# A change to a kernel

A Trainium2 kernel in raw Bass. Each change is traced through the code before it is run; then its result is given, and at the end why.

## The inputs

From the reference program:

~~~python
kernel_name = 'mk_perceiver_d2_seqx_r8_75a08e'
~~~

The reference program's inputs, by name, type and shape:

~~~text
x: float32 [8, 32, 256]
ctx_2048: float32 [8, 512, 256]
mask_BxS2_bk0: bool [8, 512]
L0_xattn_ln_w: float32 [256]
L0_xattn_ln_b: float32 [256]
L0_xattn_wq: float32 [2048, 256]
L0_xattn_wq_scale: float32 []
L0_xattn_q_in_scale: float32 [256]
L0_xattn_wqx: float32 [2048, 256]
L0_xattn_wqx_scale: float32 []
L0_xattn_qx_in_scale: float32 [256]
L0_xattn_wk: float32 [1024, 256]
L0_xattn_wk_scale: float32 []
L0_xattn_k_in_scale: float32 [256]
L0_xattn_wv: float32 [1024, 256]
L0_xattn_wv_scale: float32 []
L0_xattn_v_in_scale: float32 [256]
L0_xattn_w_kv_x: float32 [2048, 256]
L0_xattn_qln_w: float32 [128]
L0_xattn_qln_b: float32 [128]
L0_xattn_kln_w: float32 [128]
L0_xattn_kln_b: float32 [128]
L0_xattn_qxln_w: float32 [128]
L0_xattn_qxln_b: float32 [128]
L0_xattn_kxln_w: float32 [128]
L0_xattn_kxln_b: float32 [128]
L0_xattn_wproj: float32 [256, 4096]
L0_xattn_proj_w_scale: float32 []
L0_xattn_proj_in_scale: float32 []
L0_xattn_proj_smooth: float32 [4096]
L0_attn_Wxproj: float32 [129, 256]
L0_attn_Winproj: float32 [64, 256]
L0_attn_Woutproj: float32 [256, 64]
L0_attn_conv_w: float32 [256, 1, 4]
L0_attn_conv_b: float32 [256]
L0_attn_A_log: float32 [64]
L0_attn_D: float32 [256]
L0_ffn_Wr: float32 [256, 8]
L0_ffn_Wg: float32 [8, 256, 256]
L0_ffn_Wu: float32 [8, 256, 256]
L0_ffn_Wd: float32 [8, 256, 256]
L1_attn_Wq: float32 [256, 256]
L1_attn_Wk: float32 [256, 64]
L1_attn_Wv: float32 [256, 64]
L1_attn_Wo: float32 [256, 256]
L1_ffn_lut: float32 [16]
L1_ffn_gate_idx: int32 [688, 256]
L1_ffn_up_idx: int32 [688, 256]
L1_ffn_down_idx: int32 [256, 688]
~~~

## The kernel

This version passes the check below. Parts that the changes do not touch are left out, as marked.

~~~python
from contextlib import ExitStack
import concourse.bass as bass
from concourse import mybir
fp32 = mybir.dt.float32
fp32r = mybir.dt.float32r
bf16 = mybir.dt.bfloat16
u16 = mybir.dt.uint16
u8 = mybir.dt.uint8
i32 = mybir.dt.int32
ALU = mybir.AluOpType
ACT = mybir.ActivationFunctionType
AX = mybir.AxisListType.X
DS = bass.DynSlice
B, S, C, NK = 8, 32, 256, 512
T = B * S
TT, CT, KT = T // 128, C // 128, NK // 128
G, HPG, D = 8, 2, 128
NH = G * HPG
NCH = 6
VARIANT = [0, 0, 1, 3, 3, 2]
# ... lines 21 to 26 stand in the diff
LUTN = 16
NLUT = 3 * CT * IPAD
FP8_MAX = 448.0
# ... lines 30 to 38 left out
NVEC = _n
# ... lines 40 to 43 left out
NCONST = _n
FRONT, LOOP, TAIL, LATE = range(4)
WORDS = [
    ("consts", NCONST, FRONT, LATE), ("vec", NVEC, FRONT, LATE), ("small", 1008, FRONT, LATE),
    ("x", TT * C, FRONT, LATE), ("core", TT * C, FRONT, LATE), ("A_first", NH * C, FRONT, TAIL),
    ("A_last", NH * C, FRONT, LOOP), ("ctxT_ring", 2 * CT * NK, FRONT, LOOP), ("ctx_ring", 2 * KT * C, FRONT, LOOP),
    ("wkT", CT * G * D, FRONT, LOOP), ("wvT", CT * G * D, FRONT, LOOP), ("wkc", G * C, FRONT, LOOP),
    ("ctx_hi0", CT * NK, FRONT, LOOP), ("beta", NH * T, FRONT, LOOP), ("qtmp", 2560, FRONT, LOOP),
    ("wch", 2 * CT * 1024, FRONT, FRONT), ("raw", 2 * TT * 1024, FRONT, FRONT), ("lnT", CT * T, FRONT, FRONT),
# ... lines 53 to 61 stand in the diff
    ("moe", 2 * 2 * CT * T, TAIL, TAIL),
    ("ffn", 2 * IT * T, LATE, LATE), ("rot", 2 * 2 * 512 + 2 * 2 * 128 + 2 * 128 + 4 * C, LATE, LATE),
    ("rotact", 4 * 1024, LATE, LATE), ("probs", 2 * TT * NK, LATE, LATE),
]
def place():
    at, done = {}, []
    for name, words, first, last in WORDS:
# ... lines 69 to 75 left out
        at[name] = spot
# ... lines 77 to 89 left out
def build(nc, io, out):
    ctx = ExitStack()
    with ctx:
        at, words = place()
        size = {name: w for name, w, _, _ in WORDS}
        size["A"], at["A"] = size["A_first"] + size["A_last"], at["A_first"]
        def tensor(name, dtype):
            with ExitStack() as stack:
                if at[name]:
                    stack.enter_context(nc.sbuf_tensor(f"below_{name}_{dtype}", [128, at[name]], fp32))
                return stack.enter_context(nc.sbuf_tensor(f"{name}_{dtype}", [128, size[name]], dtype))
# ... lines 101 to 104 left out
        def sem(name):
            return ctx.enter_context(nc.semaphore(name))
        def buf(name, *dims, skip=0, dtype=fp32):
            n = 1
            for d in dims:
                n *= d
            wide = {fp32: 1, fp32r: 1, i32: 1, bf16: 2, u8: 4}[dtype]
            v = tensors[name, dtype if dtype == fp32r else fp32][:, skip:skip + -(-n // wide)]
            if dtype not in (fp32, fp32r):
                v = v.bitcast(dtype)
            if len(dims) == 2:
                return v.rearrange("p (a b) -> p a b", a=dims[0])
            if len(dims) == 3:
                return v.rearrange("p (a b c) -> p a b c", a=dims[0], b=dims[1])
            return v
        def bank(n, *dims):
            v = PS[:, n * 512:(n + 1) * 512]
            if len(dims) == 2:
                return v[:, 0:dims[0] * dims[1]].rearrange("p (a b) -> p a b", a=dims[0])
            if len(dims) == 3:
                return v[:, 0:dims[0] * dims[1] * dims[2]].rearrange("p (a b c) -> p a b c", a=dims[0], b=dims[1])
            return v
        consts, vec = buf("consts", NCONST), buf("vec", NVEC)
# ... lines 128 to 131 left out
        ident, ones = const("ident"), const("ones")
# ... lines 133 to 141 left out
        var, rs0, rs, nt = small(32), small(32), small(32), small(32)
# ... lines 143 to 158 left out
        core = buf("core", TT, C)
        h, hT = buf("h", TT, C), buf("hT", CT, T)
        ld_const, ld_x, ld_wkn, ld_wkT, ld_wvT = (sem(n) for n in ("ld_const", "ld_x", "ld_wkn", "ld_wkT", "ld_wvT"))
        ld_chunk = [sem("ld_chunk0"), sem("ld_chunk1")]
        ld_wpc, ld_wpx = sem("ld_wpc"), sem("ld_wpx")
        ld_idx = [sem("ld_idx0"), sem("ld_idx1"), sem("ld_idx2")]
        dve_step, act_step, pool_step = sem("dve_step"), sem("act_step"), sem("pool_step")
        ln_var, ln_rstd, ln_done = sem("ln_var"), sem("ln_rstd"), sem("ln_done")
# ... lines 167 to 173 stand in the diff
                                                                         "A_split"))
        pbd_zero, z_act, deviations, y_core = (sem(n) for n in ("pbd_zero", "z_act", "deviations", "y_core"))
        xs_ready, wk_centered, bk_ready = sem("xs_ready"), sem("wk_centered"), sem("bk_ready")
        proj_full, proj_read = sem("proj_full"), sem("proj_read")
        z_ready = sem("z_ready")
        ring_full = sem("ring_full")
        ring_read = {"act": sem("ring_read_act"), "dve": sem("ring_read_dve")}
        shifted_core, exp_core, pbd_ready, catc_even = (sem(n) for n in ("shifted_core", "exp_core", "pbd_ready",
                                                                         "catc_even"))
# ... lines 183 to 194 stand in the diff
            def __call__(self, ins):
                ins.then_inc(self.s, 1)
                self.k += 1
                self.eng.wait_ge(self.s, self.base + self.k)
            def loop(self, i, first, per):
                self.start, self.per, self.first = self.base + self.k, per, first
                self.base, self.k = (i - first) * per + self.start, 0
            def over(self, turns):
                assert self.k == self.per, self.k
                self.base, self.k = self.start + turns * self.per, 0
# ... lines 205 to 219 left out
        def act_rstd(act, step, n, k, src=None, scale=1.0):
# ... lines 221 to 256 left out
        at_p = [buf("attn", 16, 32, skip=512), buf("raw", 16, 32, skip=2048 + 512)]
        y_all = [buf("zlnT", 8, T, dtype=bf16), buf("zlnT", 8, T, skip=1024, dtype=bf16)]
        bk = wide
        catc = buf("catc", NH, T)
        assert at["A_last"] == at["A_first"] + NH * C
        A = buf("A", B, CT, NH * S)
        beta = buf("beta", NH, T)
# ... lines 264 to 278 stand in the diff
        wk_hi, wk_lo = buf("wkc", CT, G * D, dtype=fp32r), buf("wkT", CT, G * D, dtype=fp32r)
        ctx_hi = [buf("ctx_hi0", CT, NK, dtype=fp32r), buf("ctx_hi1", CT, NK, dtype=fp32r)]
        ctx_lo = [buf("ctxT_ring", CT, NK, skip=k * CT * NK, dtype=fp32r) for k in range(2)]
        A_hi = buf("qtmp", CT, NK, skip=1280, dtype=fp32r)
        A_lo = buf("A", B, CT, NH * S, dtype=fp32r)
        wpc_hi = [buf("kT", 8, C, dtype=fp32r), buf("xs", 8, C, dtype=fp32r)]
        wpc_lo, catc_r = buf("wch", NH, C, dtype=fp32r), buf("catc", NH, T, dtype=fp32r)
        SCALE = D ** -0.5
        def loop_pe(pe):
            def step(b, k, pair=None, prev=True):
                pe.wait_ge(ctx_split, b + 1)
                for t in range(KT):
                    n = 4 * b + t
                    for hf in range(2):
                        if not (prev is False and t == 0):
                            pe.wait_ge(sq_ready, 2 * n + hf - 1)
                        last = product(bank(hf), k, t, wk_hi[:, :, hf * 512:hf * 512 + 512],
                                       wk_lo[:, :, hf * 512:hf * 512 + 512])
                        last.then_inc(kx_full, 1)
                    if not (prev is False and t < 2):
                        pe.wait_ge(scaled, n - 1)
                    if t == 0:
                        pe.wait_ge(A_split, b + 1)
                    lo = A_lo[:, b, :, :] if isinstance(b, int) else A_lo[:, DS(b, 1), :, :].rearrange(
                        "p o c m -> p (o c) m")
                    product(bank(2 + t % 2), k, t, A_hi, lo).then_inc(st_full, 1)
                    if prev and t == 0:
                        maxima(b - 1)
                        if pair is not None:
                            values(pair, 0)
                    if prev and t == 1:
                        spread(b - 1)
                    if pair is not None and t == 2:
                        values(pair, 1)
                if prev:
                    mix(b - 1, 1 - k)
            def product(o, k, t, hi, lo):
                for c in range(CT):
                    x_hi, x_lo = (v[k][:, c, t * 128:t * 128 + 128] for v in (ctx_hi, ctx_lo))
                    nc.tensor.matmul(o, x_hi, hi[:, c, :], start=c == 0, stop=False)
                    nc.tensor.matmul(o, x_hi, lo[:, c, :], start=False, stop=False)
                    last = nc.tensor.matmul(o, x_lo, hi[:, c, :], start=False, stop=c == CT - 1)
                return last
# ... lines 322 to 328 stand in the diff
            def spread(b):
                pe.wait_ge(diag_ready, b + 1)
                nc.tensor.matmul(bank(4), ones, diag.rearrange("p a q -> p (a q)"), start=True,
                                 stop=True).then_inc(mb_full, 1)
# ... lines 333 to 338 stand in the diff
                                                start=t == 0, stop=t == KT - 1)
                    last.then_inc(pctx, 1)
                pe.wait_ge(psum_ready, b + 1)
                nc.tensor.matmul(bank(4), ones, ps2[:, 0, :], start=True, stop=True).then_inc(sum_full, 1)
            def project_out(j, heads, after):
                pe.wait_ge(catx_ready, after)
                for i in heads:
                    if j == 0 and i % 4 == 0:
                        pe.wait_ge(wpx_split, i // 4 + 1)
# ... lines 348 to 352 left out
            def values(p, hf):
                if isinstance(p, int):
                    pe.wait_ge(px_ready, 4 * p + 3 + hf)
                elif hf == 0:
                    pe.wait_ge(px_ready, 4 * p + 4)
                pe.wait_ge(v_read, 2 * p + hf + 1)
# ... lines 359 to 379 left out
        def loop_act(act, self_step):
            def split_A(b):
                if not (isinstance(b, int) and b == 0):
                    act.wait_ge(st_full, 4 * b)
                if isinstance(b, int):
                    part = A[:, b, :, :]
                else:
                    part = A[:, DS(b, 1), :, :].rearrange("p o c m -> p (o c) m")
                    nc.scalar.activation(nt[:, 27:28], ones[:, 0:1], ACT.Copy)
                nc.scalar.activation(A_hi, part, ACT.Copy).then_inc(A_hi_ready, 1)
            def split_context(b, k):
                act.wait_ge(ld_ctxT[k], 8 * (b - k) + 16)
                nc.scalar.activation(ctx_hi[k], ctxT[k], ACT.Copy).then_inc(ctx_hi_ready, 1)
            def step(b, k, prev=True, more=True):
                for t in range(KT):
                    n = 4 * b + t
                    k2 = t % 2
                    if not (prev is False and t < 2):
                        act.wait_ge(scaled, n - 1)
                    for hf in range(2):
                        act.wait_ge(kx_full, 2 * n + hf + 1)
# ... lines 401 to 407 stand in the diff
                            spread_rows(b - 1)
                    act.wait_ge(sq_ready, 2 * n + 2)
                    self_step(nc.scalar.activation(krs0[:, k2, :], ssq[:, k2, :], ACT.Ln, scale=1.0 / D, bias=eps))
                    nc.scalar.activation(krs0[:, k2, :], krs0[:, k2, :], ACT.Exp, scale=-0.5)\
                        .then_inc(krstd_ready, 1)
                    if prev and t == 2:
                        exponentials(b - 1, 1 - k)
                    if more and t == 1:
                        split_context(b + 1, 1 - k)
                if more:
                    split_A(b + 1)
                if prev:
                    inverse(b - 1)
            def spread_rows(b):
                act.wait_ge(m_ready, b + 1)
                for j in range(4):
                    last = nc.scalar.activation(diag[:, j, :], ident, ACT.Copy, scale=mcol[:, j:j + 1])
                last.then_inc(diag_ready, 1)
            def exponentials(b, k):
                act.wait_ge(shifted, b + 1)
                nc.scalar.activation(sS[k], sS[k], ACT.Exp, scale=SCALE).then_inc(p_ready, 1)
            def inverse(b):
                act.wait_ge(sum_full, b + 1)
                self_step(nc.scalar.activation(R, bank(4), ACT.Ln))
                nc.scalar.activation(R, R, ACT.Exp, scale=-1.0).then_inc(r_ready, 1)
# ... lines 433 to 443 left out
            act.wait_ge(st_full, 4 * B)
            for i in range(4):
                nc.scalar.activation(wpx_hi[:, 4 * i:4 * i + 4, :], wpx[:, 4 * i:4 * i + 4, :], ACT.Copy)\
                    .then_inc(wpx_hi_ready, 1)
            spread_rows(7)
            exponentials(7, 1)
            inverse(7)
# ... lines 451 to 526 stand in the diff
                    self_step(nc.vector.tensor_scalar(kvar, ssq[:, t % 2, :], 1.0 / D, EPS, ALU.mult, ALU.add))
                    dve.wait_ge(krstd_ready, n + 1)
                    newton(dve, self_step, krs, krs0[:, t % 2, :], kvar, knt)
                    dve.wait_ge(st_full, n + 1)
                    if t == 0 and prev and not (isinstance(b, int) and b < 2):
                        dve.wait_ge(pctx, 2 * b - 2)
                    nc.vector.tensor_tensor(sS[k][:, t, :].rearrange("p (g q) -> p g q", g=G), bank(2 + t % 2, G, 64),
                                            krs.unsqueeze(2).broadcast_to([128, G, 64]), ALU.mult)\
# ... lines 535 to 571 stand in the diff
            def shift(b, k):
                dve.wait_ge(mb_full, b + 1)
                self_step(nc.vector.tensor_tensor(nm.rearrange("p (a q) -> p a q", a=NH), bank(4, NH, S),
                                                  beta[:, :, DS(b * S, S)], ALU.subtract))
                nc.vector.tensor_tensor(sS[k], sS[k], nm.unsqueeze(1).broadcast_to([128, KT, 512]), ALU.subtract)\
# ... lines 577 to 583 stand in the diff
                    dve.wait_ge(v_full, b)
                for c in range(CT):
                    nc.vector.tensor_tensor(px[:, c, :, k * S:(k + 1) * S], bank(5 + c, NH, S),
                                            R.rearrange("p (a q) -> p a q", a=NH), ALU.mult).then_inc(px_ready, 1)
            def read_values(p, hf):
                dve.wait_ge(v_full, 2 * p + hf + 1)
# ... lines 590 to 593 left out
            def quantize_values(p, hf):
                heads = slice(8 * hf, 8 * hf + 8)
                dve.wait_ge(v_read, 2 * p + hf + 2)
# ... lines 597 to 603 left out
                nc.vector.tensor_tensor(dst, t_q.rearrange("p (a q) -> p a q", a=8),
                                        m_q.rearrange("p (a q) -> p a q", a=8), ALU.subtract)\
# ... lines 606 to 630 stand in the diff
            for hf in range(2):
                m = slice(256 * hf, 256 * hf + 256)
                self_step(nc.vector.scalar_tensor_tensor(nm[:, m], bank(4)[:, m], -1.0, R[:, m], ALU.mult, ALU.mult))
                self_step(nc.vector.scalar_tensor_tensor(R[:, m], nm[:, m], 2.0, R[:, m], ALU.add, ALU.mult))
                for c in range(CT):
                    last = nc.vector.tensor_tensor(px[:, c, 8 * hf:8 * hf + 8, S:2 * S],
                                                   bank(5 + c, NH, S)[:, 8 * hf:8 * hf + 8, :],
                                                   R[:, m].rearrange("p (a q) -> p a q", a=8), ALU.mult)
                last.then_inc(px_ready, 1)
            for hf in range(2):
# ... lines 641 to 650 stand in the diff
        o_ = [0]
        def ssm(*dims):
# ... lines 653 to 655 left out
            view = buf("ssm", *dims, skip=o_[0])
# ... lines 657 to 689 left out
        ld_w = {n: sem("ld_" + n) for n in ("ssm", "keysT", "keys", "mask", "rot")}
        ld_e, ld_down = [sem("ld_experts0"), sem("ld_experts1")], sem("ld_down")
        x_ready, turned, hT_ready, diag_d, hpad_zero = (sem(n) for n in (
            "x_ready", "turned", "hT_ready", "diag_d", "hpad_zero"))
        ssm_p, conv_ready, ssm_x, soft_in, soft_out, decay, hm_ready, ssm_out_full = (sem(n) for n in (
            "ssm_p", "conv_ready", "ssm_x", "soft_in", "soft_out", "decay", "hm_ready", "ssm_out_full"))
        route_full, gap_ready, gap_exp, gu_full, silu_ready, act_ready, down_full, moe_added = (sem(n) for n in (
            "route_full", "gap_ready", "gap_exp", "gu_full", "silu_ready", "act_ready", "down_full", "moe_added"))
        mask_ready, sc_full, sc_shift, sc_exp, pt_full, pt_ready, read_full = (sem(n) for n in (
            "mask_ready", "sc_full", "sc_shift", "sc_exp", "pt_full", "pt_ready", "read_full"))
        qkv_full, rot_ready, v_ready, rsc_full, rsc_shift, rsc_exp, rp_ready, rmix_full, oT_ready, wo_full = (
            sem(n) for n in ("qkv_full", "rot_ready", "v_ready", "rsc_full", "rsc_shift", "rsc_exp", "rp_ready",
                             "rmix_full", "oT_ready", "wo_full"))
        ffn_full, ffn_silu, ffn_ready, ffn_out, stored = (sem(n) for n in (
            "ffn_full", "ffn_silu", "ffn_ready", "ffn_out", "stored"))
        oT_ready_act = sem("oT_ready_act")
        XC = {"proj": 1, "ssm": 2, "moe": 3, "read": 4, "rot": 5, "ffn": 6}
        def tail_sync(sp):
            sp.wait_ge(loop_over, 3)
            sp.dma_start(w_ssm, io["ssm_in"]).then_inc(ld_w["ssm"], 16)
            sp.dma_start(w_ssmo, io["ssm_out"]).then_inc(ld_w["ssm"], 16)
            sp.dma_start(wr, io["router"]).then_inc(ld_w["ssm"], 16)
            for k in range(2):
                sp.dma_start(wgu[k], io["gate_up"][k]).then_inc(ld_e[k], 16)
            for j in range(TT):
                for b4 in range(4):
                    sp.dma_start(mask_raw[32 * b4:32 * b4 + 32, j, :],
                                 io["mask"][4 * j + b4:4 * j + b4 + 1, :].broadcast_to([32, NK // 4])).then_inc(ld_w["mask"], 16)
            sp.dma_start(wdn, io["down"]).then_inc(ld_down, 16)
            sp.wait_ge(proj_out, 2)
            for b in range(B):
                sp.dma_start(keysT_all[:, :, b, :], io["ctxT"][b]).then_inc(ld_w["keysT"], 16)
            for b in range(2):
                sp.dma_start(keys_all[:, b, :, :], io["ctx"][b]).then_inc(ld_w["keys"], 16)
# ... lines 724 to 727 left out
            with sp.Fori(1, 4) as i:
                for k in range(2):
                    load_expert(2 * i + k, k)
                    sp.dma_start(keys_all[:, DS(2 * i + k, 1), :, :].rearrange("p o t c -> p (o t) c"),
                                 io["ctx"][DS(2 * i + k, 1)].rearrange("o p t c -> (o p) t c")).then_inc(ld_w["keys"], 16)
            sp.wait_ge(x_ready, XC["moe"])
            sp.dma_start(wq_r.rearrange("p (a c) n -> p a c n", a=2), io["wq_rot"]).then_inc(ld_w["rot"], 16)
            sp.dma_start(wk_r.rearrange("p (a c) n -> p a c n", a=2), io["wk_rot"]).then_inc(ld_w["rot"], 16)
            sp.dma_start(wv_r, io["wv_rot"]).then_inc(ld_w["rot"], 16)
            sp.dma_start(wo_r, io["wo_rot"]).then_inc(ld_w["rot"], 16)
# ... lines 738 to 741 left out
        def tail_pe(pe):
# ... lines 743 to 882 left out
                    last = nc.tensor.matmul(o[:, j, :], oT[:, a, j * 128:j * 128 + 128], wo_r[:, a, :],
                                            start=a == 0, stop=a == 3)
# ... lines 885 to 891 stand in the diff
                    for a in range(2):
                        for c in range(CT):
                            w0 = c * IPAD + (2 * i + a) * 128
# ... lines 895 to 900 stand in the diff
                    if j == 0 and i % 2 == 0:
                        pe.wait_ge(ffn_ready, i // 2 + 1)
                    last = nc.tensor.matmul(o[:, j, :], hm[:, i, j * 128:j * 128 + 128],
                                            lutw[:, 2, i * C:(i + 1) * C], start=i == 0, stop=i == IT - 1)
# ... lines 905 to 961 left out
        def tail_pool(pool, step):
# ... lines 963 to 965 left out
                last = nc.gpsimd.tensor_tensor(diagD[:, c, :], ident, col("ssm_d", c).broadcast_to([128, 128]), ALU.mult)
            last.then_inc(diag_d, 1)
# ... lines 968 to 976 stand in the diff
                token_norm(dve, step, x, h, 6 + k).then_inc(ln_done, 1)
                dve.wait_ge(turned, k)
# ... lines 979 to 1023 left out
            def over(a):
                return a.unsqueeze(2).broadcast_to([128, TT, NE])
# ... lines 1026 to 1033 left out
            nc.vector.tensor_tensor(gate2[:, 1, :], top[:, 1, :], top[:, 0, :], ALU.subtract).then_inc(gap_ready, 1)
# ... lines 1035 to 1060 left out
            dve.wait_ge(mask_ready, 1)
            step(nc.vector.tensor_reduce(attends, mask, AX, ALU.max))
            add_expert(0, 0)
# ... lines 1064 to 1074 stand in the diff
            dve.wait_ge(moe_added, 9)
# ... lines 1076 to 1087 stand in the diff
            dve.wait_ge(read_full, 1)
            for j in range(TT):
                last = nc.vector.scalar_tensor_tensor(x[:, j, :], bank(4 + j)[:, 0:C], asum[:, j:j + 1], x[:, j, :],
# ... lines 1091 to 1103 left out
            for half in range(2):
# ... lines 1105 to 1109 left out
                nc.vector.tensor_tensor(rs_[:, m, :], rs_[:, m, :], amax[:, m].unsqueeze(2).broadcast_to([128, 16, 32]),
                                        ALU.subtract).then_inc(rsc_shift, 1)
# ... lines 1112 to 1135 left out
        def _(sp):
            sp.dma_start(x, io["x"]).then_inc(ld_x, 16)
            sp.dma_start(vec, io["vectors"]).then_inc(ld_const, 16)
            sp.dma_start(consts, io["consts"]).then_inc(ld_const, 16)
            sp.dma_start(wch[0], io["chunks"][0]).then_inc(ld_chunk[0], 16)
            sp.dma_start(wkn, io["wk_nat"]).then_inc(ld_wkn, 16)
            sp.dma_start(wch[1], io["chunks"][1]).then_inc(ld_chunk[1], 16)
            sp.dma_start(wkT, io["wkT"]).then_inc(ld_wkT, 16)
            for n in range(2, NCH):
                sp.wait_ge(proj_full, 4 * (n - 1))
                sp.dma_start(wch[n % 2], io["chunks"][n]).then_inc(ld_chunk[n % 2], 16)
                if n == 3:
                    for b in range(2):
                        sp.dma_start(ctxT[b], io["ctxT"][b]).then_inc(ld_ctxT[b], 16)
                        sp.dma_start(keysr[b], io["ctx"][b]).then_inc(ld_ctx[b], 16)
                    sp.dma_start(wvT, io["wvT"]).then_inc(ld_wvT, 16)
# ... lines 1152 to 1161 stand in the diff
            def load_ctx(b, k):
                sp.wait_ge(pctx, 2 * b - 2)
                sp.dma_start(keysr[k], io["ctx"][DS(b, 1)].rearrange("o p c n -> (o p) c n")).then_inc(ld_ctx[k], 16)
            load_ctxT(2, 0)
            with sp.Fori(1, 3) as i:
# ... lines 1167 to 1171 left out
            sp.dma_start(wpx, io["wproj"][:, NH:2 * NH, :]).then_inc(ld_wpx, 16)
# ... lines 1173 to 1176 left out
        def _(pe):
# ... lines 1178 to 1190 left out
            def project(n):
                pe.wait_ge(xs_ready, SCALED.index(VARIANT[n]) + 1)
                pe.wait_ge(ld_chunk[n % 2], 16 * (n // 2 + 1))
                for q in range(4):
                    j, hf = q // 2, q % 2
# ... lines 1196 to 1288 left out
        def _(act):
# ... lines 1290 to 1297 left out
            def read_chunk(n):
                for q in range(4):
                    j, hf = q // 2, q % 2
# ... lines 1301 to 1383 left out
            nc.scalar.activation(ctx_hi[0], ctxT[0], ACT.Copy).then_inc(ctx_hi_ready, 1)
# ... lines 1385 to 1392 left out
            nc.scalar.activation(nt[:, 31:32], nt[:, 0:1], ACT.Copy).then_inc(front_over, 1)
# ... lines 1394 to 1396 left out
        def _(pool):
# ... lines 1398 to 1403 left out
            def finish_rounding(n):
                pool.wait_ge(rounded, n + 1)
                m, t = rounding[n % 2]
                nc.gpsimd.tensor_tensor(catc_flat[n], t, m, ALU.subtract).then_inc(catc_even, 1)
            pool.wait_ge(wk_hi_ready, 1)
            nc.gpsimd.tensor_tensor(wk_lo, wkT, wk_hi, ALU.subtract).then_inc(wk_split, 1)
            pool.wait_ge(ctx_hi_ready, 1)
            nc.gpsimd.tensor_tensor(ctx_lo[0], ctxT[0], ctx_hi[0], ALU.subtract).then_inc(ctx_split, 1)
            for i in range(2):
                pool.wait_ge(wpc_hi_ready, i + 1)
                nc.gpsimd.tensor_tensor(wpc_lo[:, 8 * i:8 * i + 8, :], wpc[:, 8 * i:8 * i + 8, :], wpc_hi[i],
                                        ALU.subtract).then_inc(wpc_split, 1)
# ... lines 1416 to 1422 left out
        def _(dve):
# ... lines 1424 to 1453 left out
            def norm_heads(n):
# ... lines 1455 to 1465 left out
                nc.vector.tensor_tensor(nt[:, 0:NH], nt[:, 0:NH], mv[:, :, 1], ALU.add).then_inc(ln_var, 1)
# ... lines 1467 to 1479 left out
            def read_turn_cross(n):
                u0 = RING_AT[f"turn{n}"]
                if n:
                    dve.wait_ge(ring_full, RING_AT[f"A{n - 1}"] + 8)
# ... lines 1484 to 1499 left out
            nc.vector.tensor_tensor(heads, heads, nt[:, 0:CT * G].unsqueeze(2).broadcast_to([128, CT * G, D]),
                                    ALU.subtract).then_inc(wk_centered, 1)
# ... lines 1502 to 1504 left out
            def core_scores(low):
# ... lines 1506 to 1520 left out
                nc.vector.tensor_tensor(at_s[low], at_s[low], amax[:, 0:16].unsqueeze(2).broadcast_to([128, 16, 32]),
                                        ALU.subtract).then_inc(shifted_core, 1)
# ... lines 1523 to 1538 left out
            for n in range(4):
# ... lines 1540 to 1552 left out
                if n % 2:
                    nc.vector.tensor_tensor(catc_flat[n], t, m, ALU.subtract).then_inc(catc_odd, 1)
            nc.vector.memset(nt[:, 29:30], 0.0).then_inc(front_over, 1)
            loop_dve(dve, step)
            tail_dve(dve, step)
def kernel(**inputs):
# ... lines 1559 to 1567 left out
    X, M = "L0_xattn_", "L0_attn_"
# ... lines 1569 to 1586 left out
    consts = np.ascontiguousarray(np.concatenate([
# ... lines 1588 to 1604 left out
    idx = [np.concatenate([a["L1_ffn_gate_idx"].astype(np.int32).T, pad], 1),
           np.concatenate([a["L1_ffn_up_idx"].astype(np.int32).T, pad], 1),
           np.concatenate([a["L1_ffn_down_idx"].astype(np.int32).T, pad.T], 0)]
    idx = np.stack([tiles(t).reshape(128, CT * IPAD) for t in idx], 1)
# ... lines 1609 to 1611 left out
    arrays = {
        "consts": consts, "vectors": vectors, "x": tiles(a["x"].reshape(T, C)),
# ... lines 1614 to 1617 left out
        "idx": idx, "ssm_in": tiles(wx), "ssm_out": a[M + "Woutproj"].T, "router": tiles(a["L0_ffn_Wr"]),
        "gate_up": np.stack([a["L0_ffn_" + n].reshape(NE, CT, 128, C).transpose(0, 2, 1, 3).reshape(NE, 128, CT * C)
                             for n in ("Wg", "Wu")], 2),
        "down": a["L0_ffn_Wd"].reshape(NE, CT, 128, C).transpose(2, 0, 1, 3).reshape(128, NE, CT * C),
        "mask": mask,
        "wq_rot": np.stack([tiles(padded(wq)), tiles(padded(wq[..., swap]))], 1),
# ... lines 1624 to 1630 stand in the diff
        sent["in_" + name] = v
        io[name] = nc.dram_tensor("in_" + name, v.shape, mybir.dt.from_np(v.dtype), kind="ExternalInput").ap()
    out = nc.dram_tensor("out_x", (128, TT, C), fp32, kind="ExternalOutput").ap()
    build(nc, io, out)
    r = run_bass_kernel_spmd(nc, [sent], core_ids=[0])
    return r.results[0]["out_x"].transpose(1, 0, 2).reshape(B, S, C)
~~~

## The check

Each version is built for the chip and then run in the instruction-level simulator with its race detector on. The run must end, and the outputs must be finite and agree with the reference within bounds. A version can fail by a data race, a semaphore race, a deadlock, NaN or inf, wrong values, a read of memory that it has not written, or a refusal by the build. The simulator fills memory that was never written with NaN and refuses most reads of bytes that still belong to an earlier tile.

## Change 1, to the kernel above

~~~diff
--- before.py
+++ after.py
@@ -21,6 +21,7 @@
 SCALED = [0, 1, 3, 2]
 EPS = 1e-5
 SSM = 64
+TURN = 2 * (16 + 3 + 3) + 8
 NE = 8
 INTER, IPAD = 688, 768
 IT = IPAD // 128
@@ -53,9 +54,9 @@
     ("xs", 4 * CT * T, FRONT, FRONT), ("zlnT", 8 * T, FRONT, FRONT), ("uT", 8 * T, FRONT, FRONT),
     ("kT", G * T, FRONT, FRONT), ("v", TT * 1024, FRONT, FRONT), ("attn", 1024, FRONT, FRONT),
     ("catc", NH * T, FRONT, FRONT),
-    ("s", 2 * KT * NK, LOOP, LOOP), ("sq", 512, LOOP, LOOP), ("vecs", 6 * NK, LOOP, LOOP),
+    ("s", 2 * KT * NK, LOOP, LOOP), ("sq", 64, LOOP, LOOP), ("vecs", 6 * NK, LOOP, LOOP),
     ("px", CT * NH * 64, LOOP, LOOP), ("ctx_hi1", CT * NK, LOOP, LOOP), ("catx", NH * T, LOOP, TAIL),
-    ("luttmp", 2 * CT * IPAD, LOOP, LATE), ("lutw", NLUT, LOOP, LATE), ("idx", NLUT // 4, LOOP, LATE),
+    ("luttmp", 3 * CT * IPAD, LOOP, TAIL), ("lutw", NLUT, LOOP, LATE), ("idx", NLUT // 4, LOOP, LATE),
     ("keysT", CT * B * NK, TAIL, LATE), ("keys", B * KT * C, TAIL, LATE), ("mask", 2 * TT * NK, TAIL, LATE),
     ("h", TT * C, TAIL, LATE), ("hT", CT * T, TAIL, LATE), ("maskraw", TT * NK // 4, TAIL, TAIL),
     ("ssm", 3400, TAIL, TAIL), ("gateup", 2 * 2 * CT * C, TAIL, TAIL), ("down", NE * CT * C, TAIL, TAIL),
@@ -167,7 +168,7 @@
         low_full, low_read = sem("low_full"), {"act": sem("low_read_act"), "dve": sem("low_read_dve")}
         u_ready = sem("u_ready")
         rounded, catc_odd = sem("rounded"), sem("catc_odd")
-        lut_zero, wpx_hi_ready, wpx_split = sem("lut_zero"), sem("wpx_hi_ready"), sem("wpx_split")
+        wpx_hi_ready, wpx_split = sem("wpx_hi_ready"), sem("wpx_split")
         wk_hi_ready, wk_split, wpc_hi_ready, wpc_split = (sem(n) for n in ("wk_hi_ready", "wk_split", "wpc_hi_ready",
                                                                            "wpc_split"))
         ctx_hi_ready, ctx_split, A_hi_ready, A_split = (sem(n) for n in ("ctx_hi_ready", "ctx_split", "A_hi_ready",
@@ -183,12 +184,13 @@
         front_over, loop_over = sem("front_over"), sem("loop_over")
         ld_ctxT, ld_ctx = [sem("ld_ctxT0"), sem("ld_ctxT1")], [sem("ld_ctx0"), sem("ld_ctx1")]
         kx_full, sq_ready, krstd_ready = (sem(n) for n in ("kx_full", "sq_ready", "krstd_ready"))
-        st_full, scaled, mx_ready, mxf_ready, tr_full, m_ready, diag_ready, mb_full = (sem(n) for n in (
-            "st_full", "scaled", "mx_ready", "mxf_ready", "tr_full", "m_ready", "diag_ready", "mb_full"))
+        st_full, scaled, sum_read, mxf_ready, tr_full, m_ready, diag_ready, mb_full = (sem(n) for n in (
+            "st_full", "scaled", "sum_read", "mxf_ready", "tr_full", "m_ready", "diag_ready", "mb_full"))
         shifted, p_ready, psum_ready, sum_full, r_ready, pctx, px_ready = (sem(n) for n in (
             "shifted", "p_ready", "psum_ready", "sum_full", "r_ready", "pctx", "px_ready"))
         v_full, v_read, catx_ready, proj_out = (sem(n) for n in ("v_full", "v_read", "catx_ready", "proj_out"))
-        idx_ready, lut_term, lut_added = sem("idx_ready"), sem("lut_term"), sem("lut_added")
+        idx_ready, lut_term = sem("idx_ready"), sem("lut_term")
+        lut_added = [sem("lut_added0"), sem("lut_added1"), sem("lut_added2")]
         class Steps:
             def __init__(self, eng, s):
                 self.eng, self.s, self.base, self.k = eng, s, 0, 0
@@ -264,15 +266,15 @@
         ctxT = [buf("ctxT_ring", CT, NK), buf("ctxT_ring", CT, NK, skip=CT * NK)]
         keysr = [buf("ctx_ring", KT, C), buf("ctx_ring", KT, C, skip=KT * C)]
         sS = [buf("s", KT, NK), buf("s", KT, NK, skip=KT * NK)]
-        sq = buf("sq", 1024, dtype=bf16)
+        sq = buf("sq", 128, dtype=bf16)
         mx, nm, R = buf("vecs", 512), buf("vecs", 512, skip=512), buf("vecs", 512, skip=1536)
         diag = buf("vecs", 4, 128, skip=1024)
         ps2 = buf("vecs", 2, 512, skip=2048)
         px = buf("px", CT, NH, 64)
         catx = buf("catx", NH, T, dtype=fp32r)
         idx = buf("idx", 3, CT * IPAD, dtype=u8)
-        lutt = [buf("luttmp", CT * IPAD), buf("luttmp", CT * IPAD, skip=CT * IPAD)]
-        idx_raw = buf("luttmp", 2, CT * IPAD, dtype=i32)
+        lutt = buf("luttmp", 3, CT * IPAD)
+        idx_raw = buf("luttmp", 3, CT * IPAD, dtype=i32)
         lutw = buf("lutw", 3, CT * IPAD)
         wpx = buf("A_first", NH, C)
         wpx_lo, wpx_hi = buf("A_first", NH, C, dtype=fp32r), buf("A", NH, C, skip=NH * C, dtype=fp32r)
@@ -322,7 +324,7 @@
             def maxima(b):
                 pe.wait_ge(mxf_ready, b + 1)
                 if not (isinstance(b, int) and b == 0):
-                    pe.wait_ge(px_ready, 2 * b)
+                    pe.wait_ge(sum_read, b)
                 for j in range(4):
                     last = nc.tensor.transpose(bank(4, 4, 128)[:, j, :], mx[:, j * 128:j * 128 + 128], ident)
                 last.then_inc(tr_full, 1)
@@ -333,6 +335,8 @@
             def mix(b, k):
                 pe.wait_ge(p_ready, b + 1)
                 pe.wait_ge(ld_ctx[k], 8 * (b - k) + 16)
+                if not (isinstance(b, int) and b == 0):
+                    pe.wait_ge(px_ready, 2 * b)
                 for c in range(CT):
                     for t in range(KT):
                         last = nc.tensor.matmul(bank(5 + c), keysr[k][:, t, c * 128:c * 128 + 128], sS[k][:, t, :],
@@ -401,7 +405,7 @@
                         if not (prev is False and t == 0):
                             act.wait_ge(sq_ready, 2 * n + hf - 1)
                         for g in range(4):
-                            last = nc.scalar.activation(sq[:, (4 * hf + g) * D:(4 * hf + g + 1) * D], bank(hf)[:, g * D:(g + 1) * D], ACT.Square,
+                            last = nc.scalar.activation(sq, bank(hf)[:, g * D:(g + 1) * D], ACT.Square,
                                                         accum_out=ssq[:, k2, 4 * hf + g:4 * hf + g + 1])
                         last.then_inc(sq_ready, 1)
                         if prev and t == 1 and hf == 0:
@@ -451,76 +455,32 @@
             nc.scalar.activation(nt[:, 31:32], nt[:, 0:1], ACT.Copy).then_inc(loop_over, 1)
         def terms(e0, which):
             for q in which:
-                n = 3 * e0 + q
-                nc.vector.wait_ge(lut_added, n if q else n + 1)
+                m = q % 3
                 jc, jl = CONST["iota"].start + q // 3, COL["lut"].start + q // 3
-                nc.vector.tensor_scalar(lutt[q % 2], idx[:, q % 3, :], consts[:, DS(e0 + jc, 1)],
+                first = isinstance(e0, int) and e0 + q // 3 == 0
+                if first:
+                    nc.vector.wait_ge(idx_ready, m + 1)
+                elif not (isinstance(e0, int) and e0 + q // 3 == 1):
+                    nc.vector.wait_ge(lut_added[m], 16 * (e0 + q // 3 - 1))
+                nc.vector.tensor_scalar(lutw[:, m, :] if first else lutt[:, m, :], idx[:, m, :], consts[:, DS(e0 + jc, 1)],
                                         vec[:, DS(e0 + jl, 1)], ALU.is_equal, ALU.mult).then_inc(lut_term, 1)
-        def add(e0, which):
+        def add(pool, e0, which):
             for q in which:
-                n = 3 * e0 + q
-                nc.gpsimd.wait_ge(lut_term, n + 1)
-                if not (isinstance(e0, int) and n < 3) and q < 3:
-                    nc.gpsimd.wait_ge(lut_added, n - 1)
-                nc.gpsimd.tensor_tensor(lutw[:, q % 3, :], lutw[:, q % 3, :], lutt[q % 2], ALU.add)\
-                    .then_inc(lut_added, 1)
+                m = q % 3
+                pool.wait_ge(lut_term, 3 * e0 + q + 1)
+                pool.dma_start(lutw[:, m, :], lutt[:, m, :], accum_op=ALU.add).then_inc(lut_added[m], 16)
         def loop_pool(pool, self_step):
-            def lo_of_A(b):
-                pool.wait_ge(A_hi_ready, b + 1)
-                if isinstance(b, int):
-                    part, lo = A[:, b, :, :], A_lo[:, b, :, :]
-                else:
-                    part, lo = (v[:, DS(b, 1), :, :].rearrange("p o c m -> p (o c) m") for v in (A, A_lo))
-                    nc.gpsimd.tensor_tensor(nt[:, 28:29], ones[:, 0:1], ones[:, 0:1], ALU.mult)
-                nc.gpsimd.tensor_tensor(lo, part, A_hi, ALU.subtract).then_inc(A_split, 1)
-            def lo_of_context(b, k):
-                pool.wait_ge(ctx_hi_ready, b + 1)
-                nc.gpsimd.tensor_tensor(ctx_lo[k], ctxT[k], ctx_hi[k], ALU.subtract).then_inc(ctx_split, 1)
-            def pack(m):
+            for m in range(3):
                 pool.wait_ge(ld_idx[m], 16)
-                nc.gpsimd.tensor_copy(idx[:, m, :], idx_raw[:, m % 2, :]).then_inc(idx_ready, 1)
-            lo_of_A(0)
-            pack(0)
-            lo_of_context(1, 1)
-            pack(1)
-            lo_of_A(1)
-            pack(2)
-            pool.wait_ge(idx_ready, 3)
-            nc.gpsimd.memset(nt[:, 30:31], 0.0).then_inc(lut_added, 1)
-            def sums(b, k):
-                pool.wait_ge(p_ready, b + 1)
-                if not (isinstance(b, int) and b == 0):
-                    pool.wait_ge(sum_full, b)
-                self_step(nc.gpsimd.tensor_tensor(ps2, sS[k][:, 0:2, :], sS[k][:, 2:4, :], ALU.add))
-                nc.gpsimd.tensor_tensor(ps2[:, 0, :], ps2[:, 0, :], ps2[:, 1, :], ALU.add).then_inc(psum_ready, 1)
-            def step(b, k, e0, more=True):
-                add(e0, range(4 * k, 4 * k + 1))
-                if more:
-                    lo_of_context(b + 1, 1 - k)
-                sums(b - 1, 1 - k)
-                add(e0, range(4 * k + 1, 4 * k + 2))
-                if more:
-                    lo_of_A(b + 1)
-                add(e0, range(4 * k + 2, 9 if k else 4))
-            lo_of_context(2, 0)
-            sums(0, 0)
-            pool.wait_ge(lut_zero, 1)
-            lo_of_A(2)
-            add(0, range(3))
-            with pool.Fori(1, 3) as i:
-                self_step.loop(i, 1, 2)
-                step(2 * i, 0, 3 * i - 2)
-                step(2 * i + 1, 1, 3 * i - 2)
-                self_step.over(2)
-            step(6, 0, 7)
-            step(7, 1, 7, more=False)
-            add(10, range(0, 2))
-            sums(7, 1)
-            add(10, range(2, 6))
+                nc.gpsimd.tensor_copy(idx[:, m, :], idx_raw[:, m, :]).then_inc(idx_ready, 1)
+            add(pool, 0, range(3, 6))
+            with pool.Fori(1, 4) as i:
+                add(pool, 4 * i - 2, range(12))
+            add(pool, 14, range(6))
             self_step(nc.gpsimd.memset(nt[:, 30:31], 0.0))
             nc.gpsimd.memset(nt[:, 30:31], 0.0).then_inc(loop_over, 1)
         def loop_dve(dve, self_step):
-            def step(b, k, pair=None, prev=True):
+            def step(b, k, pair=None, prev=True, more=True):
                 for t in range(KT):
                     n = 4 * b + t
                     dve.wait_ge(sq_ready, 2 * n + 2)
@@ -535,37 +495,51 @@
                         .then_inc(scaled, 1)
                     if prev and t == 0:
                         maxima(b - 1)
+                    if t > 0:
+                        dve.wait_ge(scaled, n + 1)
+                        self_step(nc.vector.tensor_tensor(mx, sS[k][:, 0, :] if t == 1 else mx, sS[k][:, t, :], ALU.max))
+                    if t == 3:
+                        nc.vector.tensor_tensor(mx, mx, beta[:, :, DS(b * S, S)], ALU.add).then_inc(mxf_ready, 1)
                     if pair is not None and t == 1:
                         read_values(pair, 0)
                     if prev and t == 1:
                         shift(b - 1, 1 - k)
                     if pair is not None and t == 3:
                         read_values(pair, 1)
+                    if more and t == 2:
+                        lo_of_context(b + 1, 1 - k)
+                    if more and t == 3:
+                        lo_of_A(b + 1)
+                    if prev and t == 3:
+                        sums(b - 1, 1 - k)
                     if pair is not None and t in (1, 3):
                         quantize_values(pair, t // 2)
                     if prev:
                         table_terms(b, k, t)
-                dve.wait_ge(scaled, 4 * b + 4)
-                if prev:
-                    dve.wait_ge(tr_full, b)
-                nc.vector.tensor_reduce(mx, sS[k].rearrange("p t q -> p q t"), AX, ALU.max).then_inc(mx_ready, 1)
-                dve.wait_ge(mx_ready, b + 1)
-                nc.vector.tensor_tensor(mx, mx, beta[:, :, DS(b * S, S)], ALU.add).then_inc(mxf_ready, 1)
-                if prev:
-                    table_terms(b, k, 4)
                 if prev:
                     normalise(b - 1, 1 - k)
-                if prev:
-                    table_terms(b, k, 5)
+            def lo_of_A(b):
+                dve.wait_ge(A_hi_ready, b + 1)
+                if isinstance(b, int):
+                    part, lo = A[:, b, :, :], A_lo[:, b, :, :]
+                else:
+                    part, lo = (v[:, DS(b, 1), :, :].rearrange("p o c m -> p (o c) m") for v in (A, A_lo))
+                nc.vector.tensor_tensor(lo, part, A_hi, ALU.subtract).then_inc(A_split, 1)
+            def lo_of_context(b, k):
+                dve.wait_ge(ctx_hi_ready, b + 1)
+                nc.vector.tensor_tensor(ctx_lo[k], ctxT[k], ctx_hi[k], ALU.subtract).then_inc(ctx_split, 1)
+            def sums(b, k):
+                dve.wait_ge(p_ready, b + 1)
+                if not (isinstance(b, int) and b == 0):
+                    dve.wait_ge(sum_full, b)
+                self_step(nc.vector.tensor_tensor(ps2, sS[k][:, 0:2, :], sS[k][:, 2:4, :], ALU.add))
+                nc.vector.tensor_tensor(ps2[:, 0, :], ps2[:, 0, :], ps2[:, 1, :], ALU.add).then_inc(psum_ready, 1)
             def table_terms(b, k, at):
-                if isinstance(b, int):
-                    if at > 2:
-                        terms(0, range(at - 3, at - 2))
-                elif k == 0:
-                    if at in (0, 2, 3, 4):
-                        terms(turn_entry, range(max(at - 1, 0), max(at, 1)))
-                elif at != 1:
-                    terms(turn_entry, range(4 + max(at - 1, 0), 5 + max(at - 1, 0)))
+                if isinstance(b, int) and b == 1:
+                    if at in (2, 3):
+                        terms(0, range(3 * at - 6, 3 * at - 3))
+                else:
+                    terms(turn_entry, range(6 * k + (0, 1, 2, 4)[at], 6 * k + (1, 2, 4, 6)[at]))
             def maxima(b):
                 dve.wait_ge(tr_full, b + 1)
                 nc.vector.tensor_reduce(mcol, bank(4, 4, 128), AX, ALU.max).then_inc(m_ready, 1)
@@ -577,7 +551,8 @@
                     .then_inc(shifted, 1)
             def normalise(b, k):
                 dve.wait_ge(r_ready, b + 1)
-                self_step(nc.vector.scalar_tensor_tensor(nm, bank(4), -1.0, R, ALU.mult, ALU.mult))
+                nc.vector.scalar_tensor_tensor(nm, bank(4), -1.0, R, ALU.mult, ALU.mult).then_inc(sum_read, 1)
+                dve.wait_ge(sum_read, b + 1)
                 self_step(nc.vector.scalar_tensor_tensor(R, nm, 2.0, R, ALU.add, ALU.mult))
                 dve.wait_ge(pctx, 2 * b + 2)
                 if k == 0 and not (isinstance(b, int) and b == 0):
@@ -606,25 +581,29 @@
                     .then_inc(catx_ready, 1)
             dve.wait_ge(front_over, 4)
             nc.vector.memset(nt[:, 29:30], 0.0).then_inc(v_read, 1)
-            nc.vector.memset(lutw, 0.0).then_inc(lut_zero, 1)
+            lo_of_A(0)
             step(0, 0, prev=False)
             step(1, 1)
-            with dve.Fori(1, 4) as i:
-                self_step.loop(i, 1, 2 * (16 + 3) + 8)
-                turn_entry = 3 * i - 2
+            with dve.Fori(1, 3) as i:
+                self_step.loop(i, 1, TURN)
+                turn_entry = 4 * i - 2
                 step(2 * i, 0)
                 step(2 * i + 1, 1, pair=i - 1)
-                self_step.over(3)
+                self_step.over(2)
+            turn_entry = 10
+            step(6, 0)
+            step(7, 1, pair=2, more=False)
             self_step(nc.vector.tensor_tensor(pscale, col("proj_w_scale"), col("proj_in_scale"), ALU.mult))
             self_step(nc.vector.scalar_tensor_tensor(x, core, pscale, x, ALU.mult, ALU.add))
             maxima(7)
-            terms(10, range(0, 2))
             shift(7, 1)
             for i in range(4):
                 dve.wait_ge(wpx_hi_ready, i + 1)
                 nc.vector.tensor_tensor(wpx_lo[:, 4 * i:4 * i + 4, :], wpx[:, 4 * i:4 * i + 4, :],
                                         wpx_hi[:, 4 * i:4 * i + 4, :], ALU.subtract).then_inc(wpx_split, 1)
-            terms(10, range(2, 4))
+                if i == 1:
+                    sums(7, 1)
+            terms(14, range(6))
             dve.wait_ge(r_ready, 8)
             dve.wait_ge(pctx, 16)
             dve.wait_ge(v_full, 6)
@@ -641,10 +620,8 @@
                 read_values(3, hf)
                 quantize_values(3, hf)
                 if hf == 0:
-                    terms(10, range(4, 5))
                     dve.wait_ge(proj_out, 1)
                     nc.vector.scalar_tensor_tensor(x[:, 0, :], bank(0)[:, 0:C], pscale, x[:, 0, :], ALU.mult, ALU.add)
-            terms(10, range(5, 6))
             dve.wait_ge(catx_ready, 8)
             nc.vector.memset(nt[:, 29:30], 0.0).then_inc(loop_over, 1)
         keysT_all, keys_all = buf("keysT", CT, B, NK), buf("keys", B, KT, C)
@@ -885,7 +862,8 @@
             last.then_inc(wo_full, 1)
             turn_norm(5, 6)
             pe.wait_ge(hT_ready, 5)
-            pe.wait_ge(lut_added, 3 * LUTN + 1)
+            for m in range(2):
+                pe.wait_ge(lut_added[m], 16 * (LUTN - 1))
             for i in range(IT // 2):
                 for m in range(2):
                     o = bank(2 * i + m, 2, T)
@@ -895,6 +873,7 @@
                             last = nc.tensor.matmul(o[:, a, :], lutw[:, m, w0:w0 + 128], hT[:, c, :],
                                                     start=c == 0, stop=c == CT - 1)
                     last.then_inc(ffn_full, 1)
+            pe.wait_ge(lut_added[2], 16 * (LUTN - 1))
             for j in range(TT):
                 o = bank(6 + j, TT, C)
                 for i in range(IT):
@@ -968,9 +947,6 @@
             pool.wait_ge(ld_w["mask"], 16 * B)
             step(nc.gpsimd.tensor_copy(mask, mask_u8))
             nc.gpsimd.tensor_scalar(negm, mask, -1.0, 1e30, ALU.add, ALU.mult).then_inc(mask_ready, 1)
-            with pool.Fori(1, 4) as i:
-                add(i + 11, range(3))
-            add(15, range(3))
         def tail_dve(dve, step):
             def norm(k):
                 dve.wait_ge(x_ready, k)
@@ -1064,11 +1040,8 @@
             with dve.Fori(1, 4) as i:
                 step.loop(i, 1, 2)
                 activate(2 * i, 0)
-                terms(i + 11, range(0, 1))
                 add_expert(2 * i - 1, 1)
-                terms(i + 11, range(1, 2))
                 activate(2 * i + 1, 1)
-                terms(i + 11, range(2, 3))
                 add_expert(2 * i, 0)
                 step.over(3)
             add_expert(7, 1)
@@ -1076,12 +1049,10 @@
             nc.vector.memset(nt[:, 29:30], 0.0).then_inc(x_ready, 1)
             norm(3)
             nc.vector.tensor_copy(hT, bank(6, CT, T)).then_inc(hT_ready, 1)
-            terms(15, range(0, 2))
             for j in range(TT):
                 dve.wait_ge(sc_full, j + 1)
                 step(nc.vector.scalar_tensor_tensor(pr[:, j, :], bank(j), C ** -0.5, negm[:, j, :], ALU.mult, ALU.add))
                 nc.vector.tensor_reduce(amax[:, j:j + 1], pr[:, j, :], AX, ALU.max, negate=True).then_inc(sc_shift, 1)
-            terms(15, range(2, 3))
             dve.wait_ge(sc_exp, 2)
             step(nc.vector.reciprocal(asum[:, 0:TT], asum[:, 0:TT]))
             step(nc.vector.tensor_tensor(asum[:, 0:TT], asum[:, 0:TT], attends, ALU.mult))
@@ -1152,10 +1123,8 @@
             sp.wait_ge(proj_full, 4 * NCH)
             sp.dma_start(wpc, io["wproj"][:, 0:NH, :]).then_inc(ld_wpc, 16)
             sp.wait_ge(front_over, 4)
-            for m in range(2):
+            for m in range(3):
                 sp.dma_start(idx_raw[:, m, :], io["idx"][:, m, :]).then_inc(ld_idx[m], 16)
-            sp.wait_ge(idx_ready, 1)
-            sp.dma_start(idx_raw[:, 0, :], io["idx"][:, 2, :]).then_inc(ld_idx[2], 16)
             def load_ctxT(b, k):
                 sp.wait_ge(st_full, 4 * b - 4)
                 sp.dma_start(ctxT[k], io["ctxT"][DS(b, 1)].rearrange("o p c n -> (o p) c n")).then_inc(ld_ctxT[k], 16)
@@ -1624,7 +1593,7 @@
         "wk_rot": np.stack([tiles(padded(wk)), tiles(padded(wk[..., swap]))], 1),
         "wv_rot": tiles(padded(wv)), "wo_rot": wo.reshape(4, 128, C).transpose(1, 0, 2),
     }
-    nc = bacc.Bacc("TRN2", target_bir_lowering=False, num_devices=1)
+    nc = bacc.Bacc("TRN2", target_bir_lowering=False, num_devices=1, dynamic_dma_scratch_size=4096)
     io, sent = {}, {}
     for name, v in arrays.items():
         v = np.ascontiguousarray(v)
~~~

### Trace

1. Hunks in order.
 - `TURN = 2*(16+3+3)+8 = 52`: DVE self-steps per loop turn.
 - `WORDS`: `sq` goes from 512 to 64 words. `luttmp` goes from 3072 to 4608 words, and its last phase from LATE to TAIL.
 - Semaphores: `lut_zero` and `mx_ready` go, `sum_read` comes, `lut_added` becomes three.
 - Buffers: `sq` is 128 bf16; `lutt` and `idx_raw` have three slots each.
 - PE: `maxima` waits `sum_read`; `mix` waits `px_ready`.
 - ACT: every Square writes the whole of `sq`.
 - `terms`/`add`: entry 0 is written straight to `lutw`; later entries are added by an accumulating DMA.
 - Pool: `lo_of_A`, `lo_of_context` and `sums` move to DVE.
 - DVE: running maximum in `mx`, loop over turns 1 and 2, steps 6 and 7 unrolled, all table terms inside the loop phase.
 - Tail: PE waits `lut_added[m]`; tail terms and adds go.
 - SP loads three index slots. DMA scratch becomes 4096.

2. Table entries. `LUTN` is 16. DVE step 1 gives `terms(0, 0..2)` at t=2 and `terms(0, 3..5)` at t=3, entries 0 and 1. Turns i=1,2 use `turn_entry` 2 and 6: k=0 gives q 0..5 and k=1 gives q 6..11, entries 2 to 9. Steps 6 and 7 give 10 to 13, and `terms(14, range(6))` gives 14 and 15. Pool adds entry 1, then e0=2,6,10 with twelve each (2 to 13), then 14 and 15. That is fifteen DMAs per m, and PE waits 16*15. The counts agree.

3. Can two accumulates of one m be in flight? Term e waits `lut_added[m] >= 16*(e-1)`, so DMAs 1..e-1 have landed before `lutt[:, m, :]` is rewritten, and DMA e waits for that term at `3*e0+q+1`. For e=2 the value is 16; for e=15 it is 224. Entry 1 has no such wait but has no earlier DMA. The Trainium skill's DMA page warns that nothing protects an accumulate's destination between its read and its write; here one chain per m with a full completion count closes it. Accumulation from the GpSimd queue is legal by the same page.

4. Does term 1 overwrite `idx_raw`, which shares `luttmp`? Entry 0 waited `idx_ready >= m+1`, up to 3, after Pool's copies. Entry 1 follows on DVE. Closed. `lutw` is fully written by entry 0 before any add, so the zeroing is not missed.

5. Self-step count per DVE step: four of (`kvar` plus a newton of 3) make 16; maxima chain 3; shift 1, `sums` 1, normalise 1 make 3. Two steps give 44, and 8 for quantising give 52. It agrees with `TURN`.

6. `mx`: at t=1 the write follows `tr_full >= b` waited in `maxima(b-1)` at t=0, so PE has read the old value. The source slice 0 is covered by `scaled >= n+1`. The last add follows a self-step. Closed.

7. Bank 4: the `nm` operation increments `sum_read`; PE `maxima(b)` waits b, met by `normalise(b-1)`. For b=7, `normalise(6)` in step 7 gives 7. Banks 5 and 6: `mix` waits `px_ready >= 2b`, both reads of b-1. Closed.

8. Does DVE deadlock with ACT? At step b, `lo_of_context(b+1)` at t=2 waits `ctx_hi_ready >= b+2`, which ACT gives at its t=1. `lo_of_A(b+1)` at t=3 waits for ACT's `split_A(b+1)`, which needs `st_full >= 4b+4` and nothing later from DVE. `sums(b-1)` waits `p_ready`, given by ACT at t=2 after `shifted` from DVE t=1. No cycle. After the loop `sums(7,1)` sits at i==1: `shift(7,1)` already precedes it and ACT's `exponentials(7,1)` does not wait on `wpx_split`. No cycle.

9. `ps2`: `sums(b)` waits `sum_full >= b`, so PE has read the previous sum. Closed. The 64 words of `sq` hold exactly 128 bf16 elements, so the size is legal.

10. Who orders the writes of `sq`? Before, the target was `sq[:, (4*hf+g)*D : ...]`, eight disjoint slices per tile, and a slice was reused one tile later. The line `act.wait_ge(sq_ready, 2*n+hf-1)` is exactly the completion of the same slices in tile n-1. Tile n=5, hf=0: value 9 is met by tile 4, hf=0. Each overwrite thus followed a completion.

11. After, g=0,1,2,3 all write the same 256 bytes per partition. Only `last` carries `then_inc`, so nothing stands between g=0 and g=1. Between hf=0 and hf=1 of tile 5 the wait is 10, which is tile 4's hf=1, not tile 5's hf=0 (value 11). `kx_full >= 12` does not help either: PE waited only `sq_ready >= 10`. So even the first tile holds overlapping writes with no completion wait between them.

12. Does queue order close this? The Trainium skill calls ScalarE's queue strict FIFO, but its ScalarE page says back-to-back ACTIVATEs overlap by about 93 ns, and it states no write-to-write completion order for this engine. The bytes are never read, so values do not suffer, but a detector that needs a semaphore for an overwrite on one engine reports it. The old layout satisfied precisely that rule, at the cost of 448 extra words for data nobody reads. The suspicion stays open toward a race.

13. `luttmp` now ends at TAIL, so a LATE buffer such as `rot` or `probs` may occupy it. Entry 15's DMA reads `lutt[:, m, :]`; its completion is waited only by PE, before the FFN matmuls that read `lutw[:, m, ...]`. Pool's `loop_over` follows issue, not completion. SP loads `rot` after `x_ready`, with no printed link to `lut_added[m] >= 240`. Placement lines 69 to 75 are left out, so the overlap is possible, not shown.

14. Space: the LOOP phase grows by 1536-448 = 1088 words, 4352 bytes; the scratch shrinks from 16 KiB to 4 KiB, if the placement limit follows it. No refusal shows.

15. Weighing: table counts, self-steps, bank 4 and the moved subtractions all close. The fault met first is the repeated `sq` write in step 0, present on every schedule if same-engine overwrites are checked. The possible reuse of `luttmp` comes second and is the same kind. The forecast is a data race; the main doubt is whether an in-order ACT overwrite counts.

Verdict before the run: it fails with a data race (chance of passing: 36 in 100).

### Result

The version failed with a data race.

~~~text
RaceCondition: Single-core race (core 0)
WRITE(sq_dt.float32) without proper synchronization with prior op WRITE(sq_dt.float32) which is Activation instruction #152, but this WRITE is only synchronized with Activation instructions through #148.
Prior Instruction I-1876 : ACT Activation wait:S[kx_full]>=1 out=[dt.bfloat16@sq_dt.float32_set:[[128, 128], [1, 128]], dt.float32@small_dt.float32_set+360:[[1008, 128], [1, 1]]] in=[dt.float32@PS_set:[[4096, 128], [1, 128]], 0, 1, 0] func=ActivationFunctionType.Square 
Current Instruction I-1877 : ACT Activation out=[dt.bfloat16@sq_dt.float32_set:[[128, 128], [1, 128]], dt.float32@small_dt.float32_set+361:[[1008, 128], [1, 1]]] in=[dt.float32@PS_set+128:[[4096, 128], [1, 128]], 0, 1, 0] func=ActivationFunctionType.Square 
~~~

## Trying a fix

Step 11 found this fault: the message's I-1876 and I-1877 are g=0 and g=1 of one tile, both writing sq; the current WRITE is synchronized only through #148, not #152. Each Square needs its own target, and its own quarter of bank(hf) supplies one without extra SBUF.

~~~diff
--- before.py
+++ after.py
@@ -406,5 +406,5 @@
                             act.wait_ge(sq_ready, 2 * n + hf - 1)
                         for g in range(4):
-                            last = nc.scalar.activation(sq, bank(hf)[:, g * D:(g + 1) * D], ACT.Square,
+                            last = nc.scalar.activation(bank(hf)[:, g * D:(g + 1) * D], bank(hf)[:, g * D:(g + 1) * D], ACT.Square,
                                                         accum_out=ssq[:, k2, 4 * hf + g:4 * hf + g + 1])
                         last.then_inc(sq_ready, 1)
~~~

The four outputs are disjoint fp32 quarters. kx_full orders them after the matmuls, and sq_ready already holds back PE's next write of that bank; the raw product has no other printed reader. No buffer moves, so the space total stays. The new risk is a reader of banks 0 or 1 in left-out lines. The larger one is hidden: the reuse of luttmp after TAIL that step 13 suspects. Success is more likely than not. Chance of passing: 68 in 100.

The patched version passed the check.

The pass confirms that disjoint targets end the reported overwrite, on the simulator only; the patched version was not run on a chip. The patch cures the fault and keeps the smaller `sq`, whose 64 words no printed line now writes. "Each Square needs its own target" is too strong: a completion wait between the Squares would also order them. Restoring the eight `sq` slices is another place. Left-out readers of banks 0 and 1 were a stated guess.

## Why change 1 failed

The deciding rule comes from the message: on ACT, an overwrite of what an earlier ACT instruction wrote needs a wait or an explicit drain that covers the earlier write. Before the change, the eight slices of a tile were disjoint, and `act.wait_ge(sq_ready, 2 * n + hf - 1)` covered their reuse by the next tile.

On a chip (not run), only the checker objects. No printed line reads `sq`, the used results go to distinct `ssq` columns, and the Trainium skill's TensorE page calls ScalarE's queue strict FIFO, so whichever write lands last does not matter.

The trace in hindsight. The forecast was right. Step 11 decided it, and its values hold: tile 5 waits 9 and 10, while its own `hf` = 0 gives 11.

The result settles the doubt of step 12, whether an in-order ACT overwrite counts. Step 5 rested on a left-out newton of 3 steps, and step 13 on left-out placement lines. The possible `luttmp` reuse of step 13 is also in the patched version: its phases, its PE waits and the DMA additions are unchanged there, and the check did not object. That says nothing about a chip.

To carry over. When a throwaway output buffer shrinks so that consecutive ACT instructions write the same bytes, check for a wait or an explicit drain between each pair, even if nobody reads the bytes; an increment on only the last of a group gives neither inside the group.
